# A change to a kernel

A Trainium2 kernel in raw Bass. Each change is traced through the code before it is run; then its result is given, and at the end why.

## The inputs

The reference program's inputs, by name, type and shape:

~~~text
x: float32 [4096, 256]
src: int32 [65536]
dst: int32 [65536]
edge_attr_16: float32 [65536, 16]
edge_weight: float32 [65536]
L0_gnn_vn_emb0: float32 [256]
L0_gnn_We: float32 [5, 16, 256]
L0_gnn_be: float32 [5, 256]
L0_gnn_W1: float32 [5, 256, 512]
L0_gnn_b1: float32 [5, 512]
L0_gnn_W2: float32 [5, 512, 256]
L0_gnn_b2: float32 [5, 256]
L0_gnn_bn_g: float32 [5, 256]
L0_gnn_bn_b: float32 [5, 256]
L0_gnn_bn_m: float32 [5, 256]
L0_gnn_bn_v: float32 [5, 256]
L0_gnn_Wv1: float32 [4, 256, 256]
L0_gnn_bv1: float32 [4, 256]
L0_gnn_vn_g: float32 [4, 256]
L0_gnn_vn_b: float32 [4, 256]
L0_gnn_vn_m: float32 [4, 256]
L0_gnn_vn_v: float32 [4, 256]
L0_gnn_Wv2: float32 [4, 256, 256]
L0_gnn_bv2: float32 [4, 256]
L1_gnn_W_rel: float32 [256, 256]
L1_gnn_b_rel: float32 [256]
L1_gnn_W_root: float32 [256, 256]
L1_gnn_gamma: float32 [256]
L1_gnn_beta: float32 [256]
L2_gnn_W: float32 [256, 256]
L2_gnn_att_src: float32 [8, 32]
L2_gnn_att_dst: float32 [8, 32]
L2_gnn_bias: float32 [256]
L3_gnn_W1: float32 [256, 256]
L3_gnn_b1: float32 [256]
L3_gnn_W2: float32 [256, 256]
L3_gnn_b2: float32 [256]
L3_gnn_W3: float32 [256, 256]
L3_gnn_b3: float32 [256]
~~~

## The kernel

This version passes the check below. Parts that the changes do not touch are left out, as marked.

~~~python
import numpy as np
import concourse.bass as bass
from concourse import mybir
from contextlib import ExitStack
F32 = mybir.dt.float32
I32 = mybir.dt.int32
ALU = mybir.AluOpType
ACT = mybir.ActivationFunctionType
AX = mybir.AxisListType
P = 128
N = 4096
D = 256
# ... lines 13 to 16 left out
HEADS = 8
# ... lines 18 to 28 left out
GW = D + HEADS
AW = D + HEADS + 1
RW = AW + 3
# ... lines 32 to 35 left out
def build(nc, x, src, dst, edge_attr, edge_weight, vn_emb0, We, be, W1, b1, W2, b2, bn_g, bn_b, bn_m, bn_v,
# ... lines 37 to 39 left out
    with ctx:
# ... lines 41 to 51 left out
        H = sb("H", [P, NB * D])
        AGG = sb("AGG", [P, NB * AW])
        Y = sb("Y", [P, NB * D])
# ... lines 55 to 58 left out
        S = sb("S", [P, U, P])
# ... lines 60 to 87 left out
        tab = sb("tab", [P, 2, GW])
# ... lines 89 to 93 left out
        stats = sb("stats", [P, NB, 6])
# ... lines 95 to 154 left out
        f_tab, f_stored = sem("f_tab"), sem("f_stored")
# ... lines 156 to 196 left out
        def copied(o, i):
            return nc.vector.tensor_scalar(o, i, 1.0, None, ALU.mult)
# ... lines 199 to 247 left out
        def weighted_pass(k, loads, first_pe, first_dve):
            def block_of(t, b, pitch=D):
                return t[:, bass.ds(b * pitch, D)]
            def a_block(b):
                return nc.s_assert_within(b, 0, NB - 1, skip_runtime_bounds_check_because="a block of the octet")
            with nc.Block() as block:
# ... lines 254 to 260 left out
                def _(pe):
# ... lines 262 to 311 left out
                    for b in range(NB):
# ... lines 313 to 316 left out
                        nc.tensor.matmul(psV[:, 0:D], ones[:, :], Y[:, D * b:D * b + D],
                                         start=(b == 0), stop=(b == NB - 1))
                @block.scalar
                def _(act):
                    act.reg_mov(nw_act, 1)
                    def root(m, b):
                        act.wait_ge(w_turned, m)
                        nc.scalar.copy(tin[:, 1, :], block_of(H, b)).then_inc(w_rooted, 1)
# ... lines 325 to 347 left out
                def _(dve):
                    nc.vector.memset(AGG[:, :], 0.0)
# ... lines 350 to 357 left out
                    def add_sums():
                        a = block_of(AGG, last(), AW)
                        return nc.vector.tensor_tensor(a, a, psA[:, 0:D], ALU.add)
                    def put_in(m, b):
                        dve.wait_ge(w_turned, m)
                        copied(tin[:, 0, :], block_of(AGG, b, AW)).then_inc(w_in, 1)
                    def finish(m, b):
                        dve.wait_ge(w_result, m)
                        nc.vector.tensor_tensor(block_of(Y, b), psO[:, 0:D], bias_row[:, :], ALU.add
# ... lines 367 to 403 left out
        def message_pass(l, loads, loads_behind, first_work, w2, own_loads, next_be):
            Hc, Hn = (H, Y) if l % 2 == 0 else (Y, H)
            tmp = shared[:, 8 * D:9 * D]
            def block_of(t, b, pitch=D):
                return t[:, bass.ds(b * pitch, D)]
            def a_block(b):
                return nc.s_assert_within(b, 0, NB - 1, skip_runtime_bounds_check_because="a block of the octet")
            with nc.Block() as block:
# ... lines 412 to 510 left out
                def _(act):
                    nc.scalar.copy(whole(AGG, D, AW), whole(Hc)).then_inc(sums_start, 1)
# ... lines 513 to 527 left out
                    def move(n, b1, b2):
                        act.wait_ge(f_tab, n)
                        if next_be is not None:
                            act.dma_start(tables[(l + 1) % 2][bass.ds(b2 * P, P), :], tab[:, 0, 0:D]
                                          ).then_inc(f_stored, 16)
                        else:
                            act.dma_start(tab[:, 0, 0:D], x[bass.ds(b1 * P, P), :]).then_inc(f_stored, 16)
                    def norm_step(b):
                        if next_be is None:
                            k = act.snap(nn_act)
                            act.wait_ge(n_tab, k)
                            act.dma_start(tables[(l + 1) % 2][bass.ds(b * P, P), :], tab[:, 1, 0:D]
# ... lines 540 to 576 left out
                    else:
# ... lines 578 to 581 left out
                        act.dma_start(tables[(l + 1) % 2][(NB - 1) * P:NB * P, :], tab[:, 1, 0:D]
# ... lines 583 to 590 left out
                def _(dve):
# ... lines 592 to 601 left out
                    def add_sums():
                        a = block_of(AGG, last(), AW)
# ... lines 604 to 607 left out
                    def put_in(n, b):
                        dve.wait_ge(f_turned, n)
                        copied(tin[:, 0, :], block_of(AGG, b, AW)).then_inc(f_in, 1)
                    def normalise(b):
                        k = dve.snap(nn_dve)
                        hn = block_of(Hn, b)
# ... lines 614 to 616 left out
                        nc.vector.tensor_scalar(hn, hn, mv[:, 0, 0:1], rstd[:, 0:1], ALU.subtract, ALU.mult)
                        dve.drain()
                        dve.wait_ge(n_stored, k * 16)
                        copied(tab[:, 1, 0:D], hn).then_inc(n_tab, 1)
                        dve.drain()
                        dve.reg_add(nn_dve, nn_dve, 1)
                    def finish(n, b, before):
                        hn = block_of(Hn, b)
                        if next_be is None:
                            normalise(before)
                        if next_be is not None:
                            nc.vector.scalar_tensor_tensor(hn, tmp, 0.0, block_of(Hc, b), ALU.max, ALU.add)
                            dve.drain()
                            dve.wait_ge(f_stored, n * 16)
                            nc.vector.tensor_tensor(tab[:, 0, 0:D], hn, next_be[:, :], ALU.add).then_inc(f_tab, 1)
                            nc.vector.tensor_tensor(hn, hn, vn[:, :], ALU.add)
                        else:
                            nc.vector.tensor_tensor(hn, tmp, block_of(Hc, b), ALU.add)
                            dve.drain()
                            dve.wait_ge(f_stored, n * 16)
                            nc.vector.tensor_tensor(hn, hn, tab[:, 0, 0:D], ALU.add).then_inc(f_tab, 1)
                            dve.drain()
                            nc.vector.bn_stats(stats[:, 0, :], hn)
                            dve.drain()
                            nc.vector.bn_aggr(mv[:, 0, :], stats[:, 0, :]).then_inc(n_in, 1)
# ... lines 642 to 701 left out
        def conv_pass(n, k, bias, w, loads=None):
            final = n == 2
            def block_of(t, b, pitch=D):
                return t[:, bass.ds(b * pitch, D)]
            def a_block(b):
                return nc.s_assert_within(b, 0, NB - 1, skip_runtime_bounds_check_because="a block of the octet")
            with nc.Block() as block:
# ... lines 709 to 742 left out
                                    if u % 4 == 0:
                                        pe.wait_ge(onehot_ready, c + u + 4)
                                    ins = nc.tensor.matmul(psA[:, 0:D], S[:, u, :], ring[:, q, 0:D],
                                                           start=(u == 0), stop=(u == U - 1))
                                    if u == 0 and first:
                                        ins.then_inc(octet_free, 1)
                                    if u % 4 == 3:
                                        ins.then_inc(onehot_used, 4)
                                pe.reg_add(npe, npe, U)
                            unit(True)
                            with pe.If(cnt > 1):
                                with pe.Fori(1, cnt):
                                    m = pe.snap(nf_pe)
                                    unit(False)
                                    if not final:
                                        turn(m)
                                        result(m)
                                    pe.reg_add(nf_pe, nf_pe, 1)
                    if not final:
                        m = pe.snap(nf_pe)
                        turn(m)
                        result(m)
                        pe.drain()
                        pe.sem_inc(f_turned, 1)
                        pe.sem_inc(f_result, 1)
                    pe.reg_add(nf_pe, nf_pe, 2)
                @block.scalar
                def _(act):
                    nc.scalar.copy(whole(AGG, D, AW), whole(Y)).then_inc(sums_start, 1)
                    act.reg_mov(done_act[0], 0)
                    act.reg_mov(done_act[1], 0)
                    def copy(m):
                        if final:
                            act.wait_ge(f_in, m)
                            nc.scalar.activation(rstd[:, 0:1], mv[:, 0, 1:2],
                                                 ACT.Sqrt, bias=eps[:, 0:1]).then_inc(f_copied, 1)
                        else:
                            act.wait_ge(f_turned, m + 1)
                            nc.scalar.activation(tT[:, 0, :], psT[:, 0:D], ACT.Relu).then_inc(f_copied, 1)
                    def move(m, b):
                        act.wait_ge(f_tab, m)
                        act.dma_start((out if final else tables[(n + 1) % 2])[bass.ds(b * P, P), :], tab[:, 0, 0:D]
                                      ).then_inc(f_stored, 16)
                    with act.Fori(0, NG) as i:
                        for ob in range(OB):
                            lo, cnt = span_of(act, OB * i + ob)
                            next_indices(act, k, i, ob)
                            with act.If(cnt > 1):
                                with act.Fori(1, cnt) as j:
                                    m = act.snap(nf_act)
                                    copy(m)
                                    move(m, a_block(act.snap(done_act[0])))
                                    act.reg_mov(done_act[0], a_block(lo + j - 1))
                                    act.reg_add(nf_act, nf_act, 1)
                    m = act.snap(nf_act)
                    copy(m)
                    move(m, a_block(act.snap(done_act[0])))
                    if not final:
                        act.drain()
                        act.sem_inc(f_copied, 1)
                    move(m + 1, NB - 1)
                    act.reg_add(nf_act, nf_act, 2)
                    act.wait_ge(f_stored, act.snap(nf_act) * 16)
                    act.sem_inc(loads_seen, 1)
                @block.vector
                def _(dve):
                    nc.vector.memset(psA[:, 0:D], 0.0)
                    dve.reg_mov(last_blk, 0)
                    dve.reg_mov(done_dve[0], 0)
                    if final:
                        nc.vector.tensor_tensor(whole(H), whole(H), over(bias), ALU.add)
                    dve.drain()
                    dve.wait_ge(sums_start, L + n + 1)
                    def last():
                        return a_block(dve.snap(last_blk))
                    def dinv_of(b):
                        return dinv[:, bass.ds(b, 1)]
                    def add_sums():
                        a = block_of(AGG, last(), AW)
                        return nc.vector.tensor_tensor(a, a, psA[:, 0:D], ALU.add)
# ... lines 823 to 831 stand in the diff
                            dve.wait_ge(f_turned, m)
                            nc.vector.scalar_tensor_tensor(tin[:, 0, :], a, dinv_of(b), bias, ALU.mult, ALU.add
                                                           ).then_inc(f_in, 1)
                    def finish(m, b):
                        if final:
                            dve.wait_ge(f_copied, m)
# ... lines 838 to 844 stand in the diff
                            dve.wait_ge(f_result, m)
                            nc.vector.tensor_scalar(block_of(Y, b), psO[:, 0:D], dinv_of(b), None, ALU.mult
                                                    ).then_inc(f_used, 1)
                            dve.drain()
                            dve.wait_ge(f_stored, m * 16)
                            copied(tab[:, 0, 0:D], block_of(Y, b)).then_inc(f_tab, 1)
                    with dve.Fori(0, NG) as i:
                        for ob in range(OB):
                            h = OB * i + ob
                            lo, cnt = span_of(dve, h)
                            def unit(blk):
                                c = dve.snap(nd)
                                one_hots(dve, h, blk, c, 0)
                                dve.wait_ge(onehot_used, c + U)
                                dve.wait_ge(unit_added, c + U)
                                add_sums().then_inc(unit_added, U)
                                one_hots(dve, h, blk, c, 1)
                                dve.reg_add(nd, nd, U)
                            unit(lo)
                            dve.reg_mov(last_blk, lo)
                            with dve.If(cnt > 1):
                                with dve.Fori(1, cnt) as j:
                                    m = dve.snap(nf_dve)
                                    b = a_block(lo + j)
                                    unit(b)
                                    dve.drain()
                                    finish(m, a_block(dve.snap(done_dve[0])))
                                    put_in(m, last())
                                    dve.reg_mov(done_dve[0], last_blk)
                                    dve.reg_mov(last_blk, b)
                                    dve.reg_add(nf_dve, nf_dve, 1)
                                    dve.drain()
                    c = dve.snap(nd)
                    m = dve.snap(nf_dve)
                    dve.wait_ge(onehot_used, c + U)
                    dve.wait_ge(unit_added, c + U)
                    add_sums()
                    dve.drain()
                    finish(m, a_block(dve.snap(done_dve[0])))
                    dve.drain()
                    put_in(m, last())
                    finish(m + 1, last())
                    dve.drain()
                    if not final:
                        dve.sem_inc(f_in, 1)
                    dve.reg_add(nf_dve, nf_dve, 2)
        def attention_pass(k, loads):
            W = 3 * 2 * HEADS
            W2 = 2 * HEADS
            PW = 3 * HEADS + 1
            found = small[:, 0:U * W2].rearrange("p (u h) -> p u h", u=U)
            zeros = stk_f[:, 3 * U * P // 2:2 * U * P].bitcast(BF16)[:, 0:U * W]
            turnedS = [psE[:, 512 * g:512 * g + 256].bitcast(BF16) for g in range(2)]
            sT, dT = psE[:, 1024:1024 + P], psE[:, 1024 + P:1024 + 2 * P]
            runT, lastT = psE[:, 1536:1536 + P], psE[:, 1536 + P:1536 + 2 * P]
            GT, DT = GTp[:, P:2 * P], DTp[:, P:2 * P]
            AR = 2 * U
            hot_sets = [flat(t[:, :, :]).bitcast(BF16).rearrange("p (u e) -> p u e", u=U) for t in (tin, tT, tT2)]
            offsets = [small2[:, U * n:U * n + U] for n in range(3)]
            picks_b = scale_row[:, 0:MT * PW // 2].bitcast(BF16).rearrange("p (t w) -> p t w", w=PW)
            rest_f = flat(picks[:, :, :])[:, 0:P].rearrange("p (t h) -> p t h", h=HEADS)
            FLAG = 2.0 ** 126
            shift_now, shift_new, decay = vn[:, :], be_in[:, :], be_row[:, :]
            am, ad = flat(a_max[:, :, :]), flat(a_dst[:, :, :])
            def heads(t):
                return t.rearrange("p (b h) -> p b h", h=HEADS)
            def high(ap):
                halves = ap.bitcast(BF16).rearrange("p (e two) -> p e two", two=2)
                return halves[:, :, 1:2].rearrange("p e o -> p (e o)")
            def sums_bank(eng, c):
                start = nc.s_assert_within((c & U) * (512 // U), 0, 512,
                                           skip_runtime_bounds_check_because="0 or 512")
                return psAT[:, bass.ds(eng.snap(start), AW)]
            def in_range(b):
                return nc.s_assert_within(b, 0, NB - 1, skip_runtime_bounds_check_because="a block of the octet")
            def step_on(i, n):
                if isinstance(i, int):
                    return i + n
                return nc.s_assert_within(i + n, 0, NG - 1, skip_runtime_bounds_check_because="below NG") if n else i
            def ahead(i, ob, by, work):
# ... lines 925 to 936 left out
            with nc.Block() as block:
# ... lines 938 to 981 left out
                def _(pe):
# ... lines 983 to 1049 left out
                    def step(i, ob, picking):
                        h = OB * i + ob
                        n = 2 * (i + 1) + ob
                        def sums(c, first, u0, u1):
                            bank = sums_bank(pe, c)
                            for u in range(u0, u1):
# ... lines 1056 to 1060 left out
                                ins = nc.tensor.matmul(bank, S_att[ob if first else OB][:, u, :],
                                                       ring[:, AR + U * (ob % 2) + u, 0:AW],
# ... lines 1063 to 1193 left out
                def _(dve):
# ... lines 1195 to 1198 left out
                    nc.vector.tensor_copy(a_max[:, :, :], whole(AGG, HEADS, AW, D))
                    nc.vector.memset(psT[:, 0:AW], 0.0)
# ... lines 1201 to 1213 left out
                    def scan(n):
# ... lines 1215 to 1218 left out
                        with dve.If(uns > 0):
# ... lines 1220 to 1222 left out
                            with dve.Fori(1, P) as s:
                                nc.vector.tensor_tensor(pen[:, :], DT, DTp[:, bass.ds(P - s, P)], ALU.is_equal)
                                dve.drain()
                                nc.vector.tensor_scalar(pen[:, :], pen[:, :], 1.0, BIG, ALU.subtract, ALU.mult)
# ... lines 1227 to 1233 left out
                                nc.vector.tensor_tensor(last[:, :], last[:, :], pen[:, :], ALU.mult)
                                dve.drain()
                        with dve.Else():
# ... lines 1237 to 1239 left out
                            nc.vector.tensor_scalar(pen[:, :], pen[:, :], -BIG, None, ALU.mult)
# ... lines 1241 to 1243 left out
                        nc.vector.tensor_tensor(run[:, :], run[:, :], last[:, :], ALU.mult).then_inc(runs_ready, 1)
                        number(n + 1)
                    def split_picks(n):
# ... lines 1247 to 1250 left out
                        nc.vector.tensor_scalar(picks_b[:, :, PW - 1:PW],
                                                lastT.rearrange("p (t h) -> p t h", h=HEADS)[:, :, 0:1],
                                                FLAG, None, ALU.mult)
# ... lines 1254 to 1290 left out
                    def new_shift():
                        nc.vector.tensor_tensor(shift_new, am, ad, ALU.add)
                        dve.drain()
                        nc.vector.scalar_tensor_tensor(shift_new, shift_new, 0.2, shift_new, ALU.mult, ALU.max)
# ... lines 1295 to 1300 left out
                    def rescale(i):
# ... lines 1302 to 1306 left out
                        def unit(b, first):
                            f = decay[:, bass.ds(b * HEADS, HEADS)]
                            a = AGG[:, bass.ds(b * AW, D)].rearrange("p (h c) -> p h c", h=HEADS)
                            nc.vector.tensor_tensor(a, a, f.unsqueeze(2).to_broadcast([P, HEADS, C]), ALU.mult)
                            a = AGG[:, bass.ds(b * AW + D, HEADS)]
                            nc.vector.tensor_tensor(a, a, f, ALU.mult)
                        units(dve, lo, count, unit)
                        dve.drain()
                    def add_sums():
# ... lines 1316 to 1318 left out
                        a = AGG[:, bass.ds(in_range(dve.snap(last_blk)) * AW, AW)]
# ... lines 1320 to 1338 left out
                    def exponents(i, ob):
# ... lines 1340 to 1347 left out
                        nc.vector.scalar_tensor_tensor(al[:, :, :], al[:, :, :], 0.2, al[:, :, :],
                                                       ALU.mult, ALU.max)
# ... lines 1350 to 1352 left out
                    def step(i, ob, picking):
# ... lines 1354 to 1356 left out
                        for g in range(2):
                            r = row_slots(ob)[:, 4 * g:4 * g + 4, :]
                            hv = r[:, :, 0:D].rearrange("p u (h c) -> p u h c", h=HEADS)
                            nc.vector.tensor_tensor(
                                hv, hv, r[:, :, D:GW].unsqueeze(3).to_broadcast([P, 4, HEADS, C]),
                                ALU.mult).then_inc(weighed, 4)
# ... lines 1363 to 1397 left out
                    nc.vector.memset(whole(AGG, HEADS, AW, D), 1.0)
                    nc.vector.memset(whole(AGG, 1, AW, GW), 0.0)
                    nc.vector.tensor_tensor(shift_now, am, ad, ALU.add)
                    dve.drain()
                    nc.vector.scalar_tensor_tensor(shift_now, shift_now, 0.2, shift_now, ALU.mult, ALU.max)
# ... lines 1403 to 1547 left out
        with nc.Block() as block:
            @block.sync
            def _(sp):
# ... lines 1551 to 1554 left out
                sp.dma_start(AGG[:, 0:NO * P].rearrange("p (h v) -> p h v", v=P),
# ... lines 1556 to 1588 left out
            def _(act):
# ... lines 1590 to 1592 left out
                for c in range(4):
                    act.dma_start(whole(H)[:, 8 * c:8 * c + 8, :],
                                  x.rearrange("(b p) f -> p b f", p=P)[:, 8 * c:8 * c + 8, :]).then_inc(x_in[c], 16)
            @block.vector
            def _(dve):
# ... lines 1598 to 1606 left out
                nc.vector.memset(ring[:, :, AW - 1:RW], 1.0)
# ... lines 1608 to 1643 left out
        on_vector([
# ... lines 1645 to 1654 left out
            lambda: nc.vector.tensor_scalar(mixed, last_of, -1.0, NB - 1.0, ALU.mult, ALU.add),
            lambda: nc.vector.scalar_tensor_tensor(last_of, mixed, flag, last_of, ALU.mult, ALU.add),
            lambda: nc.vector.scalar_tensor_tensor(mixed, first_of, flag, first_of, ALU.mult, ALU.subtract),
            lambda: nc.vector.tensor_tensor(last_of, last_of, mixed, ALU.add),
            lambda: nc.vector.tensor_scalar_add(last_of, last_of, 1.0),
            lambda: nc.vector.scalar_tensor_tensor(mixed, last_of, float(NB), mixed, ALU.mult, ALU.subtract),
# ... lines 1661 to 1730 left out
        with nc.Block() as block:
# ... lines 1732 to 1737 left out
            def _(dve):
# ... lines 1739 to 1743 left out
                for c in range(4):
                    dve.wait_ge(x_in[c], 16)
                    nc.vector.tensor_tensor(blocks(Y, c), blocks(H, c), over(be_row[:, :], 8), ALU.add
                                            ).then_inc(table_made, 1)
                dve.wait_ge(features_in, 16)
                for hp in range(NO // 2):
                    if hp % 8 == 4:
                        nc.vector.tensor_tensor(blocks(H, hp // 8), blocks(H, hp // 8), over(vn[:, :], 8), ALU.add)
                    ea = AGG[:, 2 * P * hp:2 * P * hp + 2 * P]
# ... lines 1753 to 1800 left out
            def _(sp):
# ... lines 1802 to 1805 left out
                for c in range(4):
                    sp.wait_ge(table_made, c + 1)
                    sp.dma_start(node_view[:, 8 * c:8 * c + 8, :], whole(Y)[:, 8 * c:8 * c + 8, :]
# ... lines 1809 to 1820 left out
        def layer(l, last_layer):
# ... lines 1822 to 1831 left out
            def first_pe(pe):
                if not last_layer:
                    now = H if l % 2 == 0 else Y
# ... lines 1835 to 1859 left out
            def first_dve(dve):
# ... lines 1861 to 1866 left out
                chain(lambda: nc.vector.tensor_copy(ab, we_rep[:, :]),
# ... lines 1868 to 1870 left out
                      lambda: nc.vector.tensor_scalar(a, ab, wpart[:, 0:1], None, ALU.mult),
                      lambda: nc.vector.scalar_tensor_tensor(a, bb, wpart[:, 1:2], a, ALU.mult, ALU.add))
                nc.vector.scalar_tensor_tensor(we_stk[:, :], c, wpart[:, 2:3], a, ALU.mult, ALU.add
                                               ).then_inc(we_split, 1)
                dve.wait_ge(roots, l + 1)
                chain(lambda: nc.vector.reciprocal(rows[:, 0, :], rows[:, 0, :]),
                      lambda: nc.vector.tensor_tensor(scale_row[:, :], rows[:, 0, :], rows[:, 1, :], ALU.mult),
                      lambda: nc.vector.tensor_tensor(bias_row[:, :], rows[:, 4, :], rows[:, 2, :], ALU.subtract),
                      lambda: nc.vector.tensor_tensor(bias_row[:, :], bias_row[:, :], scale_row[:, :], ALU.mult),
                      lambda: nc.vector.tensor_tensor(bias_row[:, :], bias_row[:, :], rows[:, 3, :], ALU.add),
                      lambda: nc.vector.tensor_tensor(w2[:, :, :], w2[:, :, :], over(scale_row[:, :], 4), ALU.mult))
                if last_layer:
                    return
                chain(lambda: nc.vector.reciprocal(vrows[:, 0, :], vrows[:, 0, :]),
                      lambda: nc.vector.tensor_tensor(scale_row[:, :], vrows[:, 0, :], vrows[:, 1, :], ALU.mult),
                      lambda: nc.vector.tensor_tensor(vrows[:, 2, :], vrows[:, 4, :], vrows[:, 2, :], ALU.subtract),
                      lambda: nc.vector.tensor_tensor(vrows[:, 2, :], vrows[:, 2, :], scale_row[:, :], ALU.mult),
# ... lines 1888 to 1891 left out
                nc.vector.tensor_scalar(vtT, psT[:, 0:D], 1.0, None, ALU.mult).then_inc(vn_dve, 1)
                dve.wait_ge(vn_pe, VPE * l + 3)
                chain(lambda: nc.vector.tensor_tensor(vtin, psO[:, 0:D], scale_row[:, :], ALU.mult),
# ... lines 1895 to 1897 left out
                nc.vector.tensor_scalar(vtT, psT[:, 0:D], 1.0, None, ALU.mult).then_inc(vn_dve, 1)
# ... lines 1899 to 1906 left out
        def block_stats(b, t, pitch):
            return nc.vector.bn_stats(stats[:, b, :], blk(t, b, D, pitch))
# ... lines 1909 to 1917 left out
        def layer_norm(store=None, t=AGG, pitch=AW):
# ... lines 1919 to 1921 left out
            with nc.Block() as block:
                @block.vector
                def _(dve):
                    for b in range(NB):
                        ins = nc.vector.bn_aggr(mv[:, b, :], stats[:, b, :])
# ... lines 1927 to 1930 left out
                    nc.vector.scalar_tensor_tensor(shift[:, :], mv[:, :, 0:1].rearrange("p b o -> p (b o)"), -1.0,
                                                   rstd[:, :], ALU.mult, ALU.mult)
                    dve.drain().then_inc(norm_ready, 1)
                    for b in range(0, NB, 2):
                        nc.vector.tensor_scalar(H[:, D * b:D * b + D], t[:, pitch * b:pitch * b + D],
                                                mv[:, b, 0:1], rstd[:, b:b + 1], ALU.subtract, ALU.mult
                                                ).then_inc(norm_done, 1)
                @block.scalar
                def _(act):
# ... lines 1940 to 1943 left out
                    for b in range(1, NB, 2):
                        nc.scalar.activation(H[:, D * b:D * b + D], t[:, pitch * b:pitch * b + D], ACT.Identity,
# ... lines 1946 to 1948 left out
                def _(sp):
                    if store:
                        for c in range(4):
# ... lines 1952 to 1954 left out
                            sp.dma_start(store[:, b:b + NB // 4, :], whole(H)[:, b:b + NB // 4, :]
# ... lines 1956 to 1982 left out
        H, Y = Y, H
# ... lines 1984 to 2021 left out
        def sums(b0, b1):
            return rows_of(AGG, b0, b1, AW)
        on_vector([lambda: nc.vector.tensor_scalar(scale_row[:, :], psV[:, 0:D], 1.0 / N, None, ALU.mult)])
# ... lines 2025 to 2027 left out
        with nc.Block() as block:
            @block.vector
            def _(dve):
                for g in dve_groups:
                    r = rows_of(Y, GRP * g, GRP * g + GRP)
                    nc.vector.tensor_tensor(r, r, over(scale_row[:, :], GRP), ALU.subtract).then_inc(squares_dve, 1)
                prod = tin2[:, :, :]
                for r, scores in ((0, D), (1, D + HEADS)):
                    nc.vector.tensor_tensor(prod, hT[:, :, 0:D], att_rows[:, r:r + 1, :].to_broadcast([P, 2, D]),
                                            ALU.mult)
# ... lines 2038 to 2043 left out
            def _(pool):
                for g in pool_groups:
                    r = rows_of(Y, GRP * g, GRP * g + GRP)
                    nc.gpsimd.tensor_tensor(r, r, over(scale_row[:, :], GRP), ALU.subtract).then_inc(squares_pool, 1)
            @block.scalar
            def _(act):
                for g in range(NB // GRP):
# ... lines 2051 to 2054 left out
                    nc.scalar.activation(rows_of(AGG, GRP * g, GRP * g + GRP), rows_of(Y, GRP * g, GRP * g + GRP), ACT.Square
                                         ).then_inc(squared, 1)
            @block.tensor
            def _(pe):
                for b in range(NB):
                    if b % GRP == 0:
                        pe.wait_ge(squared, b // GRP + 1)
                    nc.tensor.matmul(psV[:, 0:D], ones[:, :], AGG[:, D * b:D * b + D],
# ... lines 2063 to 2065 left out
        on_vector([lambda: nc.vector.reciprocal(scale_row[:, :], scale_row[:, :]),
                   lambda: nc.vector.tensor_tensor(scale_row[:, :], scale_row[:, :], rows[:, 0, :], ALU.mult)])
        def own(b0, b1):
            return rows_of(Y, b0, b1)
        def add_h(e, b0, b1):
            return e.tensor_tensor(sums(b0, b1), sums(b0, b1), rows_of(H, b0, b1), ALU.add)
        def relu_add(e, b0, b1):
            if e is nc.vector:
                return e.scalar_tensor_tensor(own(b0, b1), own(b0, b1), 0.0, rows_of(H, b0, b1), ALU.max, ALU.add)
            e.tensor_scalar(own(b0, b1), own(b0, b1), 0.0, None, ALU.max)
            e.drain()
            return e.tensor_tensor(own(b0, b1), own(b0, b1), rows_of(H, b0, b1), ALU.add)
        on_both(lambda e, b0, b1: e.tensor_tensor(own(b0, b1), own(b0, b1), over(scale_row[:, :], b1 - b0),
                                                  ALU.mult),
                lambda e, b0, b1: e.tensor_tensor(own(b0, b1), own(b0, b1), over(rows[:, 1, :], b1 - b0), ALU.add),
                relu_add, relu_add, stats_of=(Y, D))
        layer_norm(t=Y, pitch=D)
        def pre_h(dve, b, q):
            return copied(tin[:, q, :], blk(H, b))
        def post_att(dve, b, q):
            r = result_of(q, GW + HEADS)
            nc.vector.tensor_copy(blk(flat(a_dst[:, :, :]), b, HEADS, HEADS), r[:, GW:GW + HEADS])
            return copied(blk(AGG, b, GW, AW), r[:, 0:GW])
        def store_att(sp, b, q):
            t = att_table[bass.ds(b * P, P), :] if not isinstance(b, int) else att_table[b * P:b * P + P, :]
            return sp.dma_start(t, blk(AGG, b, GW, AW))
# ... lines 2092 to 2096 left out
        den, count = whole(AGG, HEADS, AW, D), whole(AGG, 1, AW, GW)
# ... lines 2098 to 2102 left out
        def weigh_rows(e, b0, b1):
            r = sums(b0, b1).rearrange("p b (h c) -> p b h c", h=HEADS)
            return e.tensor_tensor(r, r, inverse[:, b0:b1, :].unsqueeze(3).to_broadcast([P, b1 - b0, HEADS, C]),
                                   ALU.mult)
        on_both(weigh_rows,
                lambda e, b0, b1: e.tensor_tensor(sums(b0, b1), sums(b0, b1), over(rows[:, 2, :], b1 - b0), ALU.add),
                add_h, stats_of=(AGG, AW))
# ... lines 2110 to 2114 left out
        def post_conv(dve, b, q):
            return nc.vector.tensor_scalar(blk(Y, b), result_of(q), dv(b), None, ALU.mult)
        def table_conv(pool, b, q):
            return nc.gpsimd.tensor_copy(tab[:, q, 0:D], blk(Y, b))
        def store_conv(sp, b, q):
            return sp.dma_start(node_rows(b), tab[:, q, 0:D])
# ... lines 2121 to 2144 left out
~~~

## The check

Each version is built for the chip and then run in the instruction-level simulator with its race detector on. The run must end, and the outputs must be finite and agree with the reference within bounds. A version can fail by a data race, a semaphore race, a deadlock, NaN or inf, wrong values, a read of memory that it has not written, or a refusal by the build. The simulator fills memory that was never written with NaN and refuses most reads of bytes that still belong to an earlier tile.

## Change 1, to the kernel above

~~~diff
--- before.py
+++ after.py
@@ -823,9 +823,11 @@
                     def put_in(m, b):
                         a = block_of(AGG, b, AW)
                         if final:
-                            nc.vector.scalar_tensor_tensor(a, a, dinv_of(b), block_of(H, b), ALU.mult, ALU.add)
+                            y = block_of(Y, b)
                             dve.drain()
-                            nc.vector.bn_stats(stats[:, 0, :], a)
+                            nc.vector.scalar_tensor_tensor(y, a, dinv_of(b), block_of(H, b), ALU.mult, ALU.add)
+                            dve.drain()
+                            nc.vector.bn_stats(stats[:, 0, :], y)
                             dve.drain()
                             nc.vector.bn_aggr(mv[:, 0, :], stats[:, 0, :]).then_inc(f_in, 1)
                         else:
@@ -838,7 +840,7 @@
                             nc.vector.reciprocal(rstd[:, 0:1], rstd[:, 0:1])
                             dve.drain()
                             dve.wait_ge(f_stored, m * 16)
-                            nc.vector.tensor_scalar(tab[:, 0, 0:D], block_of(AGG, b, AW),
+                            nc.vector.tensor_scalar(tab[:, 0, 0:D], block_of(Y, b),
                                                     mv[:, 0, 0:1], rstd[:, 0:1],
                                                     ALU.subtract, ALU.mult).then_inc(f_tab, 1)
                         else:
~~~

### Trace

1. Hunk 1, `put_in`, `final` branch. It names `y = block_of(Y, b)`, adds a `dve.drain()` ahead of `scalar_tensor_tensor`, moves that instruction's output from AGG block b to Y block b, and makes `bn_stats` read `y`. Hunk 2, `finish`, `final` branch. The input of the `tensor_scalar` into `tab[:, 0, 0:D]` changes from `block_of(AGG, b, AW)` to `block_of(Y, b)`. SBUF buffers AGG, Y, H, stats, mv and tab are touched. No semaphore count, PSUM bank or tag changes.

2. Shapes. Y is `[P, NB * D]`, and `block_of(Y, b)` has pitch D = 256, so block b covers columns 256b to 256b+255. For b = NB-1 it ends at NB*256, exactly the end of Y. The AGG operand keeps pitch AW = 265. All of `y`, `a` and H's block are 256 wide. `bn_stats` still takes 256 elements into the 6 of `stats[:, 0, :]`. The operands are SBUF tensors starting at partition 0, so the quadrant condition on two SBUF inputs does not arise. `dinv_of(b)` is a `[P, 1]` pointer scalar as before.

3. Is Y still wanted by another engine when DVE writes it? The scalar engine begins with `nc.scalar.copy(whole(AGG, D, AW), whole(Y)).then_inc(sums_start, 1)`, reading all of Y. DVE executes `dve.wait_ge(sums_start, L + n + 1)` before its loop. With L message passes and n = 2, the threshold is L+3, reached only by this third conv copy. The increment is attached to the copy, so the read is complete. Every Y write is behind that wait.

4. Other readers of Y: the printed PE code takes `ring[:, q, 0:D]` and S. The scalar `copy(m)` in final reads mv and eps, and `move` reads tab. Nothing printed on those queues names Y after the opening copy. Lines 709 to 742 are left out, so nothing is claimed about them.

5. Is H a different buffer from Y? `H, Y = Y, H` exchanges names of two allocations. DVE adds the bias to H at the start, followed by `dve.drain()`. Writing Y block b leaves H intact.

6. First inner trip, with m = m0, `done_dve[0]` = 0 and `last_blk` = lo, taking lo = 0. `unit(b)` runs `add_sums()` onto AGG block 0, then `dve.drain()`. `finish(m0, 0)` now reads Y block 0 before this pass has put anything there. Is that unwritten? The previous conv's `finish` wrote it, and the opening copy reads it too. This is a placeholder store: `done_act[0]` is 0, so block 0 of `out` receives discarded values, as AGG block 0 gave unnormalised ones before. mv and rstd come from the same sources as earlier.

7. The same trip's `put_in(m0, 0)` writes Y block 0, which `finish` has just read. The new first `dve.drain()` stands between that `tensor_scalar` and the write. The second drain precedes `bn_stats` reading `y`; the third precedes `bn_aggr`. The AGG read follows the drain after `unit`, so the sum is complete.

8. Second trip, m0+1: `done_dve[0]` = 0, `last_blk` = b1. `finish(m0+1, 0)` reads Y block 0, written by `put_in(m0, 0)`, with a trailing loop drain between. Its mean comes from that put_in, and `dve.wait_ge(f_copied, m)` covers the square root. It stores real block 0. A middle trip has the same one-block lag: read Y[done], write Y[last], distinct blocks.

9. Does the real store of block 0 surely land after the placeholder? DVE waits `f_stored` at m*16 before refilling tab, and `move` waits `f_tab` before the next DMA. The full count means the earlier data landed, so the order holds.

10. Tail: `add_sums()`, drain, `finish(m, done)`, drain, `put_in(m, last())`, `finish(m + 1, last())`. The last finish reads Y[last]; the drains inside `put_in` and after the reciprocal separate the write from it. Increments of f_in and f_tab are unchanged.

11. Does anything need the combined value in AGG? `add_sums` targets `last()`, and each block is combined after its sums end. The old in-place form already relied on no later sum entering it, so the value in Y equals the old one. Only `finish` printed that consumer, and hunk 2 redirects it.

12. Weighing: no changed count, no uninitialised read and no stale block appears. The riskiest access is the write of Y against the scalar engine's whole-Y copy, closed by `dve.wait_ge(sums_start, L + n + 1)`. The placeholder read of Y block 0 is closed by the new drain and the later overwrite. The forecast is a pass.

Verdict before the run: it passes the check (chance of passing: 93 in 100).

### Result

The version passed the check. It also gave the right result on a Trainium2 chip.

## Why change 1 passed

A near version failed with a data race:

~~~text
RaceCondition: Single-core race (core 0)
WRITE(H) without proper synchronization with prior op READ(H) which is DVE instruction #8737, but this WRITE is only synchronized with DVE instructions through #8736.
Prior Instruction I-28290 : DVE TensorScalarPtr out=[dt.float32@tab_set:[[528, 128], [1, 256]]] in=[dt.float32@H_set:R[DVE_tmp_28295][[8192, 128], [1, 256]], dt.float32@mv_set:[[64, 128], [1, 1]], dt.float32@rstd_set:[[32, 128], [1, 1]]] op0=AluOpType.subtract reverse0=False op1=AluOpType.mult reverse1=False apply_transpose=False is_tensor_scalar_addr=False is_scalar_tensor_tensor=False is_tensor_tensor_scan=False negate_second_output=False  update:S[f_tab]++1
[cut]
~~~

From that version to this one:

~~~diff
--- before.py
+++ after.py
@@ -825,4 +825,5 @@
                         if final:
                             y = block_of(Y, b)
+                            dve.drain()
                             nc.vector.scalar_tensor_tensor(y, a, dinv_of(b), block_of(H, b), ALU.mult, ALU.add)
                             dve.drain()
~~~

The place most likely to break is the vector queue inside the loop: `finish(m, a_block(dve.snap(done_dve[0])))` reads a block of Y into `tab`, and `put_in(m, last())` then writes a block of Y. On the first trip `done_dve[0]` is 0, so with `lo` = 0 both name block 0.

The near version lacked only the first `dve.drain()` in `put_in`. Its message names the read: a TensorScalarPtr with out `tab_set`, in `H_set` and `update:S[f_tab]++1`, which is the `tensor_scalar` of `finish`. Since `H, Y = Y, H` swaps the names, the tensor `H_set` is the code's Y. The write is likely the `scalar_tensor_tensor(y, ...)`, ordered only through #8736 while the read is #8737. The loop is the likely place, because the tail already has a drain between the two calls.

The deciding rule comes from the message, for this pair: the vector write of Y over bytes that an earlier vector instruction reads needs a drain or wait between them. It does not hold for every such pair under this check, since `nc.vector.tensor_tensor(hn, hn, vn[:, :], ALU.add)` in `message_pass` follows a read of `hn` with no drain, and that code passes. The Trainium skill's DVE page measures only a stale read after a write without a semaphore, not this order. The printed lines do not show why the old AGG form, also without that drain, passed. Against the scalar engine, `dve.wait_ge(sums_start, L + n + 1)` holds.

The trace in hindsight. The forecast was right. Step 7 decided it: it placed the new drain between the `tensor_scalar` of `finish` and the write of Y, the exact pair the near version left open. Step 11 is false in "Only `finish` printed that consumer": `bn_stats` consumes the combined value too, and hunk 1 redirects it to `y`. Step 12 ranked the whole-Y copy as riskiest, while the near run failed at the pair of step 7. Step 4 left lines 709 to 742 open; the simulator pass settles that no race of theirs with Y was flagged. The chip run gave the right result, but the version without the drain was not run there as far as is shown.

To carry over. When an instruction's output moves to a buffer that the preceding instruction on the vector queue reads at a register-held block, check for a drain between that read and the new write, including on the first trip, where both blocks can be 0.
